# A change to a kernel

A Trainium2 kernel in Tile for eight cores. Each change is traced through the code before it is run; then its result is given, and at the end why.

## The inputs

From the reference program:

~~~python
kernel_name = 'mk_prb_d1_jaxref_r8_c2dca7'
_drawn_inputs = setup_float32
def setup_float32(seed: int=0):
    np.random.seed(seed)
    _w = jnp.asarray
    def _L0_attn_setup():
        import math
        import jax, jax.numpy as jnp
        import numpy as np
        B, S, D, H = (1, 256, 256, 16)
        HD = D // H
        SCALE = HD ** (-0.5)
        EPS = 1e-05
        def _layernorm(y, w, b):
            mu = jnp.mean(y, -1, keepdims=True)
            var = jnp.mean((y - mu) ** 2, -1, keepdims=True)
            return (y - mu) * jax.lax.rsqrt(var + EPS) * w + b
        key = jax.random.key(0)
        ks = jax.random.split(key, 8)
        std = D ** (-0.5)
        return {'x': jax.random.normal(ks[0], (B, S, D), jnp.float32), 'wq': jax.random.normal(ks[1], (D, D), jnp.float32) * std, 'wk': jax.random.normal(ks[2], (D, D), jnp.float32) * std, 'wv': jax.random.normal(ks[3], (D, D), jnp.float32) * std, 'wg': jax.random.normal(ks[4], (D, D), jnp.float32) * std, 'wo': jax.random.normal(ks[5], (D, D), jnp.float32) * std, 'ln_w': jnp.ones((D,), jnp.float32), 'ln_b': jnp.zeros((D,), jnp.float32)}
    _L0_attn_in = _L0_attn_setup()
    def _L0_ffn_setup():
        import jax, jax.numpy as jnp
        import numpy as np
        B, S, H = (1, 64, 256)
        I = 192
        E = 32
        K = 4
        SCALE = 1.8
        key = jax.random.key(0)
        ks = jax.random.split(key, 9)
        init = lambda k, shape: jax.random.normal(k, shape, jnp.float32) * (1.0 / np.sqrt(shape[-1]))
        return {'x': jax.random.normal(ks[0], (B, S, H), jnp.float32), 'router_w': init(ks[1], (E, H)), 'router_b': jnp.zeros((E,), jnp.float32), 'gate_w': init(ks[2], (E, I, H)), 'up_w': init(ks[3], (E, I, H)), 'down_w': init(ks[4], (E, H, I)), 'shared_gate_w': init(ks[5], (I, H)), 'shared_up_w': init(ks[6], (I, H)), 'shared_down_w': init(ks[7], (H, I))}
    _L0_ffn_in = _L0_ffn_setup()
    _d = {'L0_attn_x': _L0_attn_in['x'], 'L0_attn_wq': _L0_attn_in['wq'], 'L0_attn_wk': _L0_attn_in['wk'], 'L0_attn_wv': _L0_attn_in['wv'], 'L0_attn_wg': _L0_attn_in['wg'], 'L0_attn_wo': _L0_attn_in['wo'], 'L0_attn_ln_w': _L0_attn_in['ln_w'], 'L0_attn_ln_b': _L0_attn_in['ln_b'], 'L0_ffn_router_w': _L0_ffn_in['router_w'], 'L0_ffn_router_b': _L0_ffn_in['router_b'], 'L0_ffn_gate_w': _L0_ffn_in['gate_w'], 'L0_ffn_up_w': _L0_ffn_in['up_w'], 'L0_ffn_down_w': _L0_ffn_in['down_w'], 'L0_ffn_shared_gate_w': _L0_ffn_in['shared_gate_w'], 'L0_ffn_shared_up_w': _L0_ffn_in['shared_up_w'], 'L0_ffn_shared_down_w': _L0_ffn_in['shared_down_w']}
    _x0 = _d['L0_attn_x']
    _d['L0_attn_x'] = jax.random.normal(jax.random.fold_in(jax.random.key(0), 1), (2, 512, 256), dtype=_x0.dtype)
    del _x0
    return _d
def setup_float32(seed=0):
    import zlib
    import numpy as np
    out = dict(_drawn_inputs(seed))
    spreads = {'L0_attn_ln_w': (1.0, 0.2), 'L0_attn_ln_b': (0.0, 0.1), 'L0_ffn_router_b': (0.0, 0.1)}
    factors = {}
    for name, (base, spread) in spreads.items():
        noise = np.random.default_rng([zlib.crc32(name.encode()), seed]).standard_normal(out[name].shape)
        drawn = base * np.exp(spread * noise) if base else spread * noise
        out[name] = jnp.asarray(drawn.astype(out[name].dtype))
    for name, factor in factors.items():
        out[name] = (out[name] * factor).astype(out[name].dtype)
    return out
def setup_inputs():
    return {k: jnp.asarray(v).astype(jnp.bfloat16) for k, v in setup_float32(0).items()}
~~~

## The kernel

This version passes the check below. Lines that stand in the diff are not repeated here, as marked.

~~~python
# ... lines 1 to 4 stand in the diff
from concourse import mybir
BF = mybir.dt.bfloat16
F32 = mybir.dt.float32
ACT = mybir.ActivationFunctionType
ALU = mybir.AluOpType
SH = ("core_a", "core_b", "hbm")
GROUP = [list(range(8))]
NE, CAP, EPS = 32, 32, 1e-5
def input_shard_spec():
    return {
        "L0_ffn_gate_w": (SH, None, None),
        "L0_ffn_up_w": (SH, None, None),
        "L0_ffn_down_w": (SH, None, None),
    }
def _consts():
    p = np.arange(128)
# ... lines 21 to 28 stand in the diff
    t = np.arange(128)
    dq = np.zeros((128, 2, 128))
    dke = np.zeros((128, 2, 128))
    dko = np.zeros((128, 2, 128))
    for m in range(2):
        h = (m * 128 + p) // 16
        g = gam[h][:, None]
        dq[:, m] = g ** t[None, :] * 0.25
        dk = g ** (-t[None, :].astype(np.float64))
# ... lines 38 to 44 stand in the diff
    dw = np.zeros((4, 128, 3, 16))
    for c in range(4):
        for i in range(3):
            if i < c:
                dist = (c * 128 - (i * 128 + p)).astype(np.float64)
                dw[c, :, i, :] = gam[None, :] ** dist[:, None]
    bf = ml_dtypes.bfloat16
    return first.astype(bf), second.astype(bf), dw.reshape(4, 128, 48).astype(np.float32)
def kernel(tc, ins, outs):
    nc = tc.nc
    x = ins["L0_attn_x"].rearrange("b s d -> (b s) d")
    out = outs[0].rearrange("b s d -> (b s) d")
    c1, c2, dwn = _consts()
    c1d = nc.inline_tensor(c1, name="kc_first")
    c2d = nc.inline_tensor(c2, name="kc_second")
# ... lines 60 to 196 stand in the diff
            for h in range(2):
                for jj in range(2):
                    j = jp * 2 + jj
                    nc.tensor.matmul(
                        g[:, h * 256 + jj * 128:h * 256 + jj * 128 + 128],
                        lhsT=xn[:, j, h * 128:(h + 1) * 128], rhs=disp[:, j].rearrange("p e c -> p (e c)"),
                        start=True, stop=True,
# ... lines 204 to 272 stand in the diff
        pt = PS(BF)
        for r in range(8):
# ... lines 275 to 280 stand in the diff
        nc.vector.tensor_copy(xa[:, 0:1, :], xn[:, bass.ds(pid_v, 1), :])
        nc.vector.tensor_copy(xa[:, 1:4, :], xn[:, bass.ds((pid_v // 4) * 4, 3), :])
        tp = PS(BF)
        for k in range(2):
            for i in range(4):
                nc.tensor.transpose(tp[:, (k * 4 + i) * 128:(k * 4 + i + 1) * 128], xa[:, i, k * 128:(k + 1) * 128], ident)
        xTa = T([128, 2, 4, 128], name="xTa")
        nc.scalar.copy(xTa[:].rearrange("p k i t -> p (k i t)"), tp[:])
        qk = PS()
        for q, w in enumerate((wq, wkv)):
            for m in range(2):
                for k in range(2):
                    nc.tensor.matmul(qk[:, q * 256 + m * 128:q * 256 + m * 128 + 128], lhsT=w[:, k, m * 128:(m + 1) * 128], rhs=xTa[:, k, 0, :], start=k == 0, stop=k == 1)
        qs = T([128, 256], name="qs")
        ke = T([128, 256], name="ke")
        ko = T([128, 256], name="ko")
        nc.vector.tensor_tensor(out=qs[:], in0=qk[:, 0:256], in1=dq, op=ALU.mult)
        nc.vector.tensor_tensor(out=ke[:], in0=qk[:, 256:512], in1=dke, op=ALU.mult)
        nc.vector.tensor_tensor(out=ko[:], in0=qk[:, 256:512], in1=dko, op=ALU.mult)
        pv = PS()
        for k in range(2):
            nc.tensor.matmul(pv[:, 0:256], lhsT=xTa[:, k, 0, :], rhs=wkv[:, k, 256:512], start=k == 0, stop=k == 1)
        vo = T([128, 256], name="vo")
        nc.scalar.copy(vo[:], pv[:, 0:256])
        kp = T([128, 3, 256], name="kp")
        vp = T([128, 3, 256], name="vp")
        for i in range(3):
            pk = PS()
            for k in range(2):
                nc.tensor.matmul(pk[:], lhsT=xTa[:, k, 1 + i, :], rhs=wkv[:, k, :], start=k == 0, stop=k == 1)
            nc.vector.tensor_tensor(
                out=kp[:, i, :].rearrange("p (h d) -> p h d", d=16), in0=pk[:, 0:256].rearrange("p (h d) -> p h d", d=16),
                in1=dw[:, i * 16:(i + 1) * 16].unsqueeze(2).to_broadcast([128, 16, 16]), op=ALU.mult,
            )
            nc.scalar.copy(vp[:, i, :], pk[:, 256:512])
        ss = T([128, 2, 128], name="ss")
        for m in range(2):
            pS = PS()
            for i in range(3):
                nc.tensor.matmul(pS[:, 0:128], lhsT=kp[:, i, m * 128:(m + 1) * 128], rhs=vp[:, i, m * 128:(m + 1) * 128], start=i == 0, stop=i == 2)
            nc.vector.tensor_tensor(out=ss[:, m, :], in0=pS[:, 0:128], in1=blkm, op=ALU.mult)
        at = T([128, 4, 4, 128], name="at")
        for b in range(4):
            sc = PS()
            for m in range(2):
                for par, kx in enumerate((ke, ko)):
                    n = m * 2 + par
                    nc.tensor.matmul(
                        sc[:, n * 128:(n + 1) * 128], lhsT=kx[b * 32:(b + 1) * 32, m * 128:(m + 1) * 128],
                        rhs=qs[b * 32:(b + 1) * 32, m * 128:(m + 1) * 128], start=True, stop=True,
                    )
            nc.vector.tensor_tensor(
                out=at[:, b], in0=sc[:].rearrange("p (n t) -> p n t", n=4),
                in1=causal.unsqueeze(1).to_broadcast([128, 4, 128]), op=ALU.mult,
            )
        yst = T([128, 2, 6], F32, name="yst")
        pys = []
        for m in range(2):
            y = PS()
            pys.append(y)
            nc.tensor.matmul(y[:, 0:128], lhsT=qs[:, m * 128:(m + 1) * 128], rhs=ss[:, m, :], start=True, stop=False)
            for hh in range(8):
                h = m * 8 + hh
                nc.tensor.matmul(
                    y[:, hh * 16:(hh + 1) * 16], lhsT=at[:, hh // 2, m * 2 + hh % 2, :], rhs=vo[:, h * 16:(h + 1) * 16],
                    start=False, stop=hh == 7,
                )
            nc.vector.bn_stats(out=yst[:, m, :], in_=y[:, 0:128])
        ymv = T([128, 2], F32, name="ymv")
        nc.vector.bn_aggr(out=ymv[:], in_=yst[:].rearrange("p m s -> p (m s)"))
        yv = T([128, 1], F32, name="yv")
        yr = T([128, 1], F32, name="yr")
        nc.vector.tensor_scalar(out=yv[:], in0=ymv[:, 1:2], scalar1=EPS, scalar2=None, op0=ALU.add)
        nc.gpsimd.tensor_tensor(out=yr[:], in0=yv[:], in1=nhalf[:, 0:1], op=ALU.pow)
        yn = T([128, 256], name="yn")
        for m in range(2):
            nc.vector.tensor_scalar(out=yn[:, m * 128:(m + 1) * 128], in0=pys[m][:, 0:128], scalar1=ymv[:, 0:1], scalar2=yr[:], op0=ALU.subtract, op1=ALU.mult)
        pg = PS()
        for m in range(2):
            for k in range(2):
                nc.tensor.matmul(pg[:, m * 128:(m + 1) * 128], lhsT=wg[:, k, m * 128:(m + 1) * 128], rhs=xTa[:, k, 0, :], start=k == 0, stop=k == 1)
        gT = T([128, 256], name="gT")
        nc.scalar.activation(out=gT[:], in_=pg[:, 0:256], func=ACT.Silu)
        ty = PS(BF)
        for m in range(2):
            nc.tensor.transpose(ty[:, m * 128:(m + 1) * 128], yn[:, m * 128:(m + 1) * 128], ident)
        zl = T([128, 256], name="zl")
        zT = T([128, 256], name="zT")
# ... lines 369 to 403 stand in the diff
~~~

## The check

Each version is built for the chip and then run in the instruction-level simulator with its race detector on. The run must end, and the outputs must be finite and agree with the reference within bounds. A version can fail by a data race, a semaphore race, a deadlock, NaN or inf, wrong values, a read of memory that it has not written, or a refusal by the build. The simulator fills memory that was never written with NaN and refuses most reads of bytes that still belong to an earlier tile. Tile gives a tile its slot at its first write; tiles of one tag take their slots in the order in which the code first writes them, while other ready work may be reordered; a deadlock over slots is found when the kernel is built.

## Change 1, to the kernel above

~~~diff
--- before.py
+++ after.py
@@ -1,4 +1,5 @@
 import math
+from contextlib import ExitStack
 import numpy as np
 import ml_dtypes
 import concourse.bass as bass
@@ -21,8 +22,7 @@
     tri = (p[:, None] < p[None, :]).astype(np.float32)
     causal = (p[:, None] <= p[None, :]).astype(np.float32)
     ident = np.eye(128, dtype=np.float32)
-    iota1 = np.broadcast_to(np.arange(1, CAP + 1, dtype=np.float32), (128, CAP))
-    ones = np.full((128, 128), 1.0, np.float32)
+    iota1 = np.broadcast_to(np.arange(CAP, dtype=np.float32) - 256.0, (128, CAP))
     blk = (p[:, None] // 16 == p[None, :] // 16).astype(np.float32)
     lin = np.linspace(np.float32(math.log(1 / 32)), np.float32(math.log(1 / 64)), 16)
     gam = 1.0 - np.exp(lin.astype(np.float64))
@@ -38,7 +38,7 @@
         ev = (h % 2 == 0)[:, None]
         dke[:, m] = dk * ev
         dko[:, m] = dk * (~ev)
-    first = np.concatenate([tri, ident, ones, iota1], 1)
+    first = np.concatenate([tri - 256.0 * ident, iota1], 1)
     second = np.concatenate(
         [causal, blk, dq.reshape(128, 256), dke.reshape(128, 256), dko.reshape(128, 256)], 1
     )
@@ -60,137 +60,150 @@
     dwd = nc.inline_tensor(dwn, name="kc_prev")
     with (
         tc.sbuf_pool(name="sb", bufs=1) as sb,
-        tc.psum_pool(name="pp", bufs=7) as pp,
+        tc.psum_pool(name="pp", bufs=6) as pp,
         tc.psum_pool(name="pf", bufs=1) as pf,
+        ExitStack() as stack,
     ):
         def T(shape, dt=BF, name=None):
             return sb.tile(shape, dt, name=name)
         def PS(dt=F32):
             return pp.tile([128, 512 if dt == F32 else 1024], dt, name="ps", tag="ps")
-        pid_sp = nc.sync.partition_id()
+        def V(out, in0, in1, op):
+            return nc.vector.tensor_tensor(out=out, in0=in0, in1=in1, op=op)
         pid_v = nc.vector.partition_id()
         pid_g = nc.gpsimd.partition_id()
         xs = T([128, 8, 256], name="xs")
         xr = x.rearrange("(n p) d -> p n d", p=128)
         nc.sync.dma_start(out=xs[:, 0:4, :], in_=xr[:, 0:4, :])
         nc.sync.dma_start(out=xs[:, 4:8, :], in_=xr[:, 4:8, :])
-        rwT = T([128, 2, NE], name="rwT")
-        nc.sync.dma_start_transpose(out=rwT[:], in_=ins["L0_ffn_router_w"][:, :])
-        xT = T([128, 2, 1024], name="xT")
-        nc.sync.dma_start_transpose(out=xT[:], in_=x)
+        rw = T([NE, 256], name="rw")
+        nc.scalar.dma_start(out=rw[:], in_=ins["L0_ffn_router_w"][:, :])
+        bb = T([128, NE], name="bb")
+        nc.scalar.dma_start(out=bb[:], in_=ins["L0_ffn_router_b"][:].partition_broadcast(128))
         k1 = T([128, c1.shape[1]], name="k1")
         nc.scalar.dma_start(out=k1[:], in_=c1d[:, :])
-        bb = T([128, NE], name="bb")
-        nc.scalar.dma_start(out=bb[:], in_=ins["L0_ffn_router_b"][:].partition_broadcast(128))
-        tri, ident, ones = k1[:, 0:128], k1[:, 128:256], k1[:, 256:384]
-        iota1 = k1[:, 384:384 + CAP]
-        wq = T([128, 2, 256], name="wq")
-        wkv = T([128, 2, 512], name="wkv")
-        wg = T([128, 2, 256], name="wg")
-        wo = T([128, 2, 256], name="wo")
+        tri, iota1 = k1[:, 0:128], k1[:, 128:128 + CAP]
         gu = T([128, 2, 2, 768], name="gu")
         dA = T([128, 1024], name="dA")
         dB = T([128, 1024], name="dB")
-        sgu = T([128, 2, 2, 192], name="sgu")
-        sdA = T([128, 256], name="sdA")
-        sdB = T([128, 256], name="sdB")
+        wg = T([128, 2, 256], name="wg")
+        wo = T([128, 2, 256], name="wo")
         tr = nc.sync.dma_start_transpose
-        tr(out=wkv[:, :, 0:256], in_=ins["L0_attn_wk"][:, :])
-        tr(out=wkv[:, :, 256:512], in_=ins["L0_attn_wv"][:, :])
-        tr(out=wq[:], in_=ins["L0_attn_wq"][:, :])
-        tr(out=gu[:, 0], in_=ins["L0_ffn_gate_w"].rearrange("e i h -> (e i) h"))
-        tr(out=gu[:, 1], in_=ins["L0_ffn_up_w"].rearrange("e i h -> (e i) h"))
+        tr(out=gu[:, 1], in_=ins["L0_ffn_gate_w"].rearrange("e i h -> (e i) h"))
+        tr(out=gu[:, 0], in_=ins["L0_ffn_up_w"].rearrange("e i h -> (e i) h"))
         dwr = ins["L0_ffn_down_w"].rearrange("e h i -> (e h) i")
         tr(out=dA[:].unsqueeze(1), in_=dwr[:, 0:128])
         tr(out=dB[:].unsqueeze(1), in_=dwr[:, 64:192])
         tr(out=wg[:], in_=ins["L0_attn_wg"][:, :])
         tr(out=wo[:], in_=ins["L0_attn_wo"][:, :])
-        tr(out=sgu[:, 0], in_=ins["L0_ffn_shared_gate_w"][:, :])
-        tr(out=sgu[:, 1], in_=ins["L0_ffn_shared_up_w"][:, :])
-        tr(out=sdA[:].unsqueeze(1), in_=ins["L0_ffn_shared_down_w"][:, 0:128])
-        tr(out=sdB[:].unsqueeze(1), in_=ins["L0_ffn_shared_down_w"][:, 64:192])
+        wn = T([128, 3, 2, 256], name="wn")
+        for i, n in enumerate(("wq", "wk", "wv")):
+            nc.scalar.dma_start(out=wn[:, i], in_=ins["L0_attn_" + n].rearrange("(b p) d -> p b d", p=128))
+        ones = T([128, 128], name="ones")
+        nc.gpsimd.memset(ones[:], 1.0)
+        ident = T([128, 128], name="ident")
+        nc.gpsimd.affine_select(out=ident[:], in_=ones[:], pattern=[[-1, 128]], compare_op=ALU.is_equal, fill=0.0, base=0, channel_multiplier=1)
+        ident = ident[:]
+        epst = T([128, 1], F32, name="epst")
+        nc.gpsimd.memset(epst[:], EPS)
+        nhalf = T([128, 1], F32, name="nhalf")
+        nc.gpsimd.memset(nhalf[:], -0.5)
+        hA = T([128, 4, 2, 128], name="hA")
+        hB = T([128, 4, 2, 128], name="hB")
+        nc.gpsimd.memset(hB[0:64].rearrange("p e c s -> p (e c s)"), 0.0)
         k2 = T([128, c2.shape[1]], name="k2")
-        nc.scalar.dma_start(out=k2[:], in_=c2d[:, :])
+        nc.gpsimd.dma_start(out=k2[:], in_=c2d[:, :])
         causal, blkm = k2[:, 0:128], k2[:, 128:256]
         dq, dke, dko = k2[:, 256:512], k2[:, 512:768], k2[:, 768:1024]
         dw = T([128, 48], F32, name="dw")
-        nc.sync.dma_start(out=dw[:].unsqueeze(1), in_=dwd[bass.ds(pid_sp % 4, 1), :, :].rearrange("c p f -> p c f"))
+        nc.gpsimd.dma_start(out=dw[:].unsqueeze(1), in_=dwd[bass.ds(pid_g % 4, 1), :, :].rearrange("c p f -> p c f"))
+        sgn = T([96, 2, 2, 256], name="sgn")
+        nc.gpsimd.dma_start(out=sgn[:, 0], in_=ins["L0_ffn_shared_gate_w"].rearrange("(b p) d -> p b d", p=96))
+        nc.gpsimd.dma_start(out=sgn[:, 1], in_=ins["L0_ffn_shared_up_w"].rearrange("(b p) d -> p b d", p=96))
+        sdn = T([128, 2, 192], name="sdn")
+        nc.gpsimd.dma_start(out=sdn[:], in_=ins["L0_ffn_shared_down_w"].rearrange("(b p) i -> p b i", p=128))
         lnw = T([128, 2], name="lnw")
         lnb = T([128, 2], name="lnb")
-        nc.scalar.dma_start(out=lnw[:], in_=ins["L0_attn_ln_w"].rearrange("(m p) -> p m", p=128), allow_slow_non_contiguous=True)
-        nc.scalar.dma_start(out=lnb[:], in_=ins["L0_attn_ln_b"].rearrange("(m p) -> p m", p=128), allow_slow_non_contiguous=True)
-        nhalf = T([128, 16], F32, name="nhalf")
-        nc.gpsimd.memset(nhalf[:], -0.5)
-        ebase = T([128, NE], F32, name="ebase")
-        nc.gpsimd.memset(ebase[:], math.e)
+        nc.gpsimd.dma_start(out=lnw[:], in_=ins["L0_attn_ln_w"].rearrange("(m p) -> p m", p=128), allow_slow_non_contiguous=True)
+        nc.gpsimd.dma_start(out=lnb[:], in_=ins["L0_attn_ln_b"].rearrange("(m p) -> p m", p=128), allow_slow_non_contiguous=True)
+        warm = T([128, 1], F32, name="warm")
+        nc.scalar.activation(out=warm[:], in_=epst[:], func=ACT.Sqrt)
+        rt = PS(BF)
+        for k in range(2):
+            nc.tensor.transpose(rt[:, k * NE:(k + 1) * NE], rw[:, k * 128:(k + 1) * 128], ident[0:NE, 0:NE])
+        rwT = T([128, 2, NE], name="rwT")
+        nc.vector.tensor_copy(rwT[:].rearrange("p k e -> p (k e)"), rt[:, 0:2 * NE])
         wb = PS()
         for k in range(2):
-            nc.tensor.matmul(wb[:, 0:NE], lhsT=ones, rhs=rwT[:, k, :], start=k == 0, stop=k == 1)
-        wbs = T([128, NE], F32, name="wbs")
-        nc.vector.tensor_scalar(out=wbs[:], in0=wb[:, 0:NE], scalar1=-1.0 / 256, scalar2=None, op0=ALU.mult)
+            nc.tensor.matmul(wb[:, 0:NE], lhsT=ones[:], rhs=rwT[:, k, :], start=k == 0, stop=k == 1)
         wc = T([128, 2, NE], F32, name="wc")
         wch = T([128, 2, NE], name="wch")
         wcl = T([128, 2, NE], name="wcl")
-        nc.vector.tensor_tensor(out=wc[:], in0=rwT[:], in1=wbs[:].unsqueeze(1).to_broadcast([128, 2, NE]), op=ALU.add)
+        for k in range(2):
+            nc.vector.scalar_tensor_tensor(out=wc[:, k], in0=wb[:, 0:NE], scalar=-1.0 / 256, in1=rwT[:, k], op0=ALU.mult, op1=ALU.add)
         nc.vector.tensor_copy(wch[:], wc[:])
-        nc.vector.tensor_tensor(out=wcl[:], in0=wc[:], in1=wch[:], op=ALU.subtract)
+        V(wcl[:], wc[:], wch[:], ALU.subtract)
+        xT = T([128, 2, 2, 512], name="xT")
         st = T([128, 8, 6], F32, name="st")
-        for j in range(8):
-            nc.vector.bn_stats(out=st[:, j, :], in_=xs[:, j, :])
-        me, mo = st[:, :, 1], st[:, :, 4]
-        ve, vo_ = st[:, :, 2], st[:, :, 5]
-        dif = T([128, 8], F32, name="dif")
-        qv = T([128, 8], F32, name="qv")
+        mv = T([128, 8, 2], F32, name="mv")
+        std = T([128, 8], F32, name="std")
         rstd = T([128, 8], F32, name="rstd")
         nmr = T([128, 8], F32, name="nmr")
-        nc.vector.tensor_tensor(out=dif[:], in0=me, in1=mo, op=ALU.subtract)
-        nc.vector.tensor_tensor(out=qv[:], in0=ve, in1=vo_, op=ALU.add)
-        nc.vector.tensor_tensor(out=dif[:], in0=dif[:], in1=dif[:], op=ALU.mult)
-        nc.vector.scalar_tensor_tensor(out=qv[:], in0=qv[:], scalar=1.0 / 64, in1=dif[:], op0=ALU.mult, op1=ALU.add)
-        nc.vector.tensor_scalar(out=qv[:], in0=qv[:], scalar1=0.25, scalar2=EPS, op0=ALU.mult, op1=ALU.add)
-        nc.gpsimd.tensor_tensor(out=rstd[:], in0=qv[:], in1=nhalf[:, 0:8], op=ALU.pow)
-        nc.vector.tensor_tensor(out=nmr[:], in0=me, in1=mo, op=ALU.add)
-        nc.vector.scalar_tensor_tensor(out=nmr[:], in0=nmr[:], scalar=-0.5, in1=rstd[:], op0=ALU.mult, op1=ALU.mult)
-        lg = PS()
-        for j in range(8):
-            for i, w in enumerate((wch, wcl)):
-                for k in range(2):
-                    nc.tensor.matmul(
-                        lg[:, j * NE:(j + 1) * NE], lhsT=xT[:, k, j * 128:(j + 1) * 128], rhs=w[:, k, :],
-                        start=(i == 0 and k == 0), stop=(i == 1 and k == 1),
-                    )
-        ls = T([128, 8, NE], F32, name="ls")
+        zs = T([128, 8, NE], F32, name="zs")
         m8 = T([128, 8, 8], F32, name="m8")
-        for j in range(8):
-            nc.vector.scalar_tensor_tensor(
-                out=ls[:, j, :], in0=lg[:, j * NE:(j + 1) * NE], scalar=rstd[:, j:j + 1], in1=bb[:],
-                op0=ALU.mult, op1=ALU.add,
-            )
-            nc.vector.max(out=m8[:, j, :], in_=ls[:, j, :])
         mk = T([128, 8, NE], name="mk")
-        nc.vector.tensor_tensor(out=mk[:], in0=ls[:], in1=m8[:, :, 3:4].to_broadcast([128, 8, NE]), op=ALU.is_ge)
-        pos = PS()
-        nc.tensor.matmul(pos[:, 0:256], lhsT=tri, rhs=mk[:].rearrange("p j e -> p (j e)"), start=True, stop=True)
-        pm = T([128, 8, NE], name="pm")
-        nc.vector.scalar_tensor_tensor(
-            out=pm[:].rearrange("p j e -> p (j e)"), in0=pos[:, 0:256], scalar=1.0,
-            in1=mk[:].rearrange("p j e -> p (j e)"), op0=ALU.add, op1=ALU.mult,
-        )
         disp = T([128, 8, 4, CAP], name="disp")
+        xn = T([128, 8, 256], name="xn")
+        pos = pf.tile([128, 512], F32, name="pos")
         for hf in range(2):
             j0 = hf * 4
-            nc.vector.tensor_tensor(
-                out=disp[:, j0:j0 + 4],
-                in0=pm[:, j0:j0 + 4, bass.ds(pid_v * 4, 4)].unsqueeze(3).to_broadcast([128, 4, 4, CAP]),
-                in1=iota1.unsqueeze(1).unsqueeze(1).to_broadcast([128, 4, 4, CAP]),
-                op=ALU.is_equal,
-            )
-        xn = T([128, 8, 256], name="xn")
-        for j in range(8):
-            nc.vector.tensor_scalar(
-                out=xn[:, j, :], in0=xs[:, j, :], scalar1=rstd[:, j:j + 1], scalar2=nmr[:, j:j + 1],
-                op0=ALU.mult, op1=ALU.add,
-            )
+            tx = PS(BF)
+            for k in range(2):
+                for j in range(4):
+                    nc.tensor.transpose(tx[:, (k * 4 + j) * 128:(k * 4 + j + 1) * 128], xs[:, j0 + j, k * 128:(k + 1) * 128], ident)
+            nc.scalar.copy(xT[:, hf].rearrange("p k t -> p (k t)"), tx[:])
+            for j in range(j0, j0 + 4):
+                nc.vector.bn_stats(out=st[:, j, :], in_=xs[:, j, :])
+                nc.vector.bn_aggr(out=mv[:, j, :], in_=st[:, j, :])
+            nc.scalar.activation(out=std[:, j0:j0 + 4], in_=mv[:, j0:j0 + 4, 1], func=ACT.Sqrt, bias=epst[:])
+            lg = PS()
+            for j in range(4):
+                for i, w in enumerate((wch, wcl)):
+                    for k in range(2):
+                        nc.tensor.matmul(
+                            lg[:, j * NE:(j + 1) * NE], lhsT=xT[:, hf, k, j * 128:(j + 1) * 128], rhs=w[:, k, :],
+                            start=(i == 0 and k == 0), stop=(i == 1 and k == 1),
+                        )
+            zh = zs[:, j0:j0 + 4, :]
+            V(zh, std[:, j0:j0 + 4].unsqueeze(2).to_broadcast([128, 4, NE]), bb[:].unsqueeze(1).to_broadcast([128, 4, NE]), ALU.mult)
+            V(zh, zh, lg[:, 0:4 * NE].rearrange("p (j e) -> p j e", e=NE), ALU.add)
+            for j in range(j0, j0 + 4):
+                nc.vector.max(out=m8[:, j, :], in_=zs[:, j, :])
+            V(mk[:, j0:j0 + 4], zh, m8[:, j0:j0 + 4, 3:4].to_broadcast([128, 4, NE]), ALU.is_ge)
+            ph = pos[:, hf * 128:(hf + 1) * 128]
+            nc.tensor.matmul(ph, lhsT=tri, rhs=mk[:, j0:j0 + 4].rearrange("p j e -> p (j e)"), start=True, stop=True)
+            p3 = ph.rearrange("p (j e) -> p j e", e=NE)
+            for c in range(2):
+                V(
+                    disp[:, j0 + 2 * c:j0 + 2 * c + 2],
+                    p3[:, 2 * c:2 * c + 2, bass.ds(pid_v * 4, 4)].unsqueeze(3).to_broadcast([128, 2, 4, CAP]),
+                    iota1.unsqueeze(1).unsqueeze(1).to_broadcast([128, 2, 4, CAP]), ALU.is_equal,
+                )
+            nc.vector.reciprocal(rstd[:, j0:j0 + 4], std[:, j0:j0 + 4])
+            nc.vector.scalar_tensor_tensor(out=nmr[:, j0:j0 + 4], in0=mv[:, j0:j0 + 4, 0], scalar=-1.0, in1=rstd[:, j0:j0 + 4], op0=ALU.mult, op1=ALU.mult)
+            for j in range(j0, j0 + 4):
+                if j % 2:
+                    nc.scalar.activation(out=xn[:, j, :], in_=xs[:, j, :], func=ACT.Identity, scale=rstd[:, j:j + 1], bias=nmr[:, j:j + 1])
+                else:
+                    nc.gpsimd.tensor_scalar(
+                        out=xn[:, j, :], in0=xs[:, j, :], scalar1=rstd[:, j:j + 1], scalar2=nmr[:, j:j + 1],
+                        op0=ALU.mult, op1=ALU.add,
+                    )
+        wtab = T([128, 1], F32, name="wtab")
+        nc.scalar.activation(out=wtab[:], in_=std[:, 7:8], func=ACT.Silu)
+        ghi = T([128, 2, 4, 128], name="ghi")
+        for q in (1, 0):
+            nc.gpsimd.tensor_copy(ghi[:, :, :, q * 64:(q + 1) * 64], gu[:, q].rearrange("p k (e i) -> p k e i", e=4)[:, :, :, 128:192])
         xg = T([128, 2, 8, 4, CAP], name="xg")
         for jp in range(4):
             g = PS()
@@ -204,69 +217,73 @@
                     )
             dst = xg[:, :, jp * 2:jp * 2 + 2].rearrange("p h j e c -> p h (j e c)")
             src = g[:].rearrange("p (h n) -> p h n", h=2)
-            if jp % 2:
+            if jp == 3:
                 nc.vector.tensor_copy(dst, src)
             else:
                 nc.scalar.copy(dst, src)
+        recv = T([128, 8, 256], name="recv")
+        og = T([128, 8, 256], name="og")
         ys = T([128, 8, 256], name="ys")
-        hA = T([128, 4, 2, 128], name="hA")
-        hB = T([128, 4, 2, 128], name="hB")
         s1 = T([128, 4, 256], name="s1")
         s2 = T([128, 4, 256], name="s2")
+        cc = stack.enter_context(tc.collective(replica_groups=GROUP, shared_outs=[recv[:], og[:]], sems=3))
         for e in range(4):
             rhs = [xg[:, k, :, e, :] for k in range(2)]
             pgu = PS()
             phi = PS()
-            for q in range(2):
+            for q in (1, 0):
                 for k in range(2):
                     nc.tensor.matmul(pgu[:, q * 256:(q + 1) * 256], lhsT=gu[:, q, k, e * 192:e * 192 + 128], rhs=rhs[k], start=k == 0, stop=k == 1)
-            for q in range(2):
-                for k in range(2):
-                    nc.tensor.matmul(phi[64:128, q * 256:(q + 1) * 256], lhsT=gu[:, q, k, e * 192 + 128:e * 192 + 192], rhs=rhs[k], start=k == 0, stop=k == 1)
-            nc.scalar.activation(out=s1[:, e, :], in_=pgu[:, 0:256], func=ACT.Silu)
+            for k in range(2):
+                nc.tensor.matmul(phi[:, 0:256], lhsT=ghi[:, k, e, :], rhs=rhs[k], start=k == 0, stop=k == 1)
+            nc.scalar.activation(out=s1[:, e, :], in_=pgu[:, 256:512], func=ACT.Silu)
             nc.scalar.activation(out=s2[64:128, e, :], in_=phi[64:128, 0:256], func=ACT.Silu)
-            for hx, s, pu, lo in ((hA, s1, pgu, 0), (hB, s2, phi, 64)):
-                nc.vector.tensor_tensor(
-                    out=hx[lo:128, e].rearrange("p ch (j a) -> p j ch a", a=16),
-                    in0=s[lo:128, e, :].rearrange("p (j ch a) -> p j ch a", ch=2, a=16),
-                    in1=pu[lo:128, 256:512].rearrange("p (j ch a) -> p j ch a", ch=2, a=16), op=ALU.mult,
+            for hx, s, pu, lo in ((hA, s1, pgu[:, 0:256], 0), (hB, s2, phi[0:64, 0:256], 64)):
+                V(
+                    hx[lo:128, e].rearrange("p ch (j a) -> p j ch a", a=16),
+                    s[lo:128, e, :].rearrange("p (j ch a) -> p j ch a", ch=2, a=16),
+                    pu.rearrange("p (j ch a) -> p j ch a", ch=2, a=16), ALU.mult,
                 )
             py = PS()
             for ch in range(2):
                 o = py[:, ch * 256:(ch + 1) * 256]
                 nc.tensor.matmul(o, lhsT=hA[:, e, ch, :], rhs=dA[:, e * 256:(e + 1) * 256], start=True, stop=False)
-                nc.tensor.matmul(o, lhsT=hB[64:128, e, ch, :], rhs=dB[64:128, e * 256:(e + 1) * 256], start=False, stop=True)
+                nc.tensor.matmul(o, lhsT=hB[:, e, ch, :], rhs=dB[:, e * 256:(e + 1) * 256], start=False, stop=True)
             dst = ys[:, e * 2:e * 2 + 2, :].rearrange("p b f -> p (b f)")
             if e % 2:
                 nc.vector.tensor_copy(dst, py[:])
             else:
                 nc.scalar.copy(dst, py[:])
-        recv = T([128, 8, 256], name="recv")
-        with tc.collective(replica_groups=GROUP, shared_outs=[recv[:]], sems=1) as cc:
-            (rs,) = cc.sems
-            inc = cc.remote_dma_broadcast_einops(recv[:], ys[:], remote_sem=rs, rearrange="R (S a) b f -> S (b a) R f")
-            cc.wait_inc(rs, inc, acquire=[recv[:]])
+            if e % 2:
+                hp = e // 2
+                src, dst = ys[:, hp * 4:hp * 4 + 4, :], recv[hp * 64:hp * 64 + 64]
+                inc = cc.remote_dma_broadcast_einops(dst, src, remote_sem=cc.sems[hp], rearrange="R (S a) b f -> S (b a) R f")
+                cc.wait_inc(cc.sems[hp], inc, acquire=[dst])
         lo = T([128, NE], F32, name="lo")
-        pmo = T([128, NE], name="pmo")
+        pmo = T([128, NE], F32, name="pmo")
+        ro = T([128, 1], F32, name="ro")
         mo8 = T([128, 8], F32, name="mo8")
-        nc.vector.tensor_copy(lo[:].unsqueeze(1), ls[:, bass.ds(pid_v, 1), :])
-        nc.vector.tensor_copy(pmo[:].unsqueeze(1), pm[:, bass.ds(pid_v, 1), :])
+        nc.vector.tensor_copy(lo[:].unsqueeze(1), zs[:, bass.ds(pid_v, 1), :])
+        nc.vector.tensor_copy(pmo[:], pos[:, bass.ds(pid_v * NE, NE)])
+        nc.vector.tensor_copy(ro[:], rstd[:, bass.ds(pid_v, 1)])
         nc.vector.max(out=mo8[:], in_=lo[:])
-        nc.vector.tensor_scalar(out=lo[:], in0=lo[:], scalar1=mo8[:, 0:1], scalar2=None, op0=ALU.subtract)
+        nc.vector.tensor_scalar(out=lo[:], in0=lo[:], scalar1=mo8[:, 0:1], scalar2=ro[:], op0=ALU.subtract, op1=ALU.mult)
+        th = T([128, NE], F32, name="th")
+        nc.scalar.activation(out=th[:], in_=lo[:], func=ACT.Tanh, scale=0.5)
+        den = T([128, NE], F32, name="den")
+        nc.vector.tensor_scalar(out=den[:], in0=th[:], scalar1=-1.0, scalar2=1.0, op0=ALU.mult, op1=ALU.add)
+        nc.vector.reciprocal(den[:], den[:])
         ex = T([128, NE], F32, name="ex")
-        nc.gpsimd.tensor_tensor(out=ex[:], in0=ebase[:], in1=lo[:], op=ALU.pow)
+        nc.vector.scalar_tensor_tensor(out=ex[:], in0=th[:], scalar=1.0, in1=den[:], op0=ALU.add, op1=ALU.mult)
         exm = T([128, NE], F32, name="exm")
         ssum = T([128, 1], F32, name="ssum")
-        nc.vector.scalar_tensor_tensor(out=exm[:], in0=pmo[:], scalar=0.0, in1=ex[:], op0=ALU.is_gt, op1=ALU.mult, accum_out=ssum[:])
+        nc.vector.scalar_tensor_tensor(out=exm[:], in0=pmo[:], scalar=0.0, in1=ex[:], op0=ALU.is_lt, op1=ALU.mult, accum_out=ssum[:])
         rsum = T([128, 1], F32, name="rsum")
         nc.vector.reciprocal(rsum[:], ssum[:])
         cmb = T([128, NE], name="cmb")
         nc.vector.tensor_scalar(out=cmb[:], in0=exm[:], scalar1=rsum[:], scalar2=1.8, op0=ALU.mult, op1=ALU.mult)
         po = T([128, NE, CAP], name="po")
-        nc.vector.tensor_tensor(
-            out=po[:], in0=pmo[:].unsqueeze(2).to_broadcast([128, NE, CAP]),
-            in1=iota1.unsqueeze(1).to_broadcast([128, NE, CAP]), op=ALU.is_equal,
-        )
+        V(po[:], pmo[:].unsqueeze(2).to_broadcast([128, NE, CAP]), iota1.unsqueeze(1).to_broadcast([128, NE, CAP]), ALU.is_equal)
         pw = T([128, NE, CAP], name="pw")
         nc.gpsimd.tensor_tensor(out=pw[:], in0=po[:], in1=cmb[:].unsqueeze(2).to_broadcast([128, NE, CAP]), op=ALU.mult)
         pwf = pw[:].rearrange("p e c -> p (e c)")
@@ -275,6 +292,13 @@
             nc.tensor.transpose(pt[:, r * 128:(r + 1) * 128], pwf[:, r * 128:(r + 1) * 128], ident)
         pwT = T([128, 1024], name="pwT")
         nc.scalar.copy(pwT[:], pt[:])
+        wqkv = T([128, 2, 768], name="wqkv")
+        for k in range(2):
+            wt = PS(BF)
+            for i in range(6):
+                nc.tensor.transpose(wt[:, i * 128:(i + 1) * 128], wn[:, i // 2, i % 2, k * 128:(k + 1) * 128], ident)
+            nc.scalar.copy(wqkv[:, k, :], wt[:, 0:768])
+        wq, wkv = wqkv[:, :, 0:256], wqkv[:, :, 256:768]
         xo = T([128, 256], name="xo")
         nc.gpsimd.tensor_copy(xo[:].unsqueeze(1), xs[:, bass.ds(pid_g, 1), :])
         xa = T([128, 4, 256], name="xa")
@@ -369,35 +393,43 @@
         for m in range(2):
             nc.vector.tensor_scalar(out=zl[:, m * 128:(m + 1) * 128], in0=ty[:, m * 128:(m + 1) * 128], scalar1=lnw[:, m:m + 1], scalar2=lnb[:, m:m + 1], op0=ALU.mult, op1=ALU.add)
         nc.vector.tensor_tensor(out=zT[:], in0=zl[:], in1=gT[:], op=ALU.mult)
+        sgu = T([128, 2, 2, 2, 96], name="sgu")
+        wt = PS(BF)
+        for k in range(2):
+            for q in range(2):
+                for i in range(2):
+                    n = (k * 2 + q) * 2 + i
+                    nc.tensor.transpose(wt[:, n * 96:(n + 1) * 96], sgn[:, q, i, k * 128:(k + 1) * 128], ident[0:96, 0:96])
+        nc.scalar.copy(sgu[:].rearrange("p k q b i -> p (k q b i)"), wt[:, 0:768])
+        sd = T([96, 2, 256], name="sd")
+        wt = PS(BF)
+        for i in range(2):
+            for h in range(2):
+                nc.tensor.transpose(wt[0:96, (i * 2 + h) * 128:(i * 2 + h + 1) * 128], sdn[:, h, i * 96:(i + 1) * 96], ident)
+        nc.vector.tensor_copy(sd[:].rearrange("p b h -> p (b h)"), wt[0:96, 0:512])
         psg = PS()
-        psh = PS()
         for q in range(2):
-            for k in range(2):
-                nc.tensor.matmul(psg[:, q * 128:(q + 1) * 128], lhsT=sgu[:, q, k, 0:128], rhs=xTa[:, k, 0, :], start=k == 0, stop=k == 1)
-        for q in range(2):
-            for k in range(2):
-                nc.tensor.matmul(psh[64:128, q * 128:(q + 1) * 128], lhsT=sgu[:, q, k, 128:192], rhs=xTa[:, k, 0, :], start=k == 0, stop=k == 1)
-        sA = T([128, 128], name="sA")
-        sB = T([128, 128], name="sB")
-        hsA = T([128, 128], name="hsA")
-        hsB = T([128, 128], name="hsB")
-        nc.scalar.activation(out=sA[:], in_=psg[:, 0:128], func=ACT.Silu)
-        nc.scalar.activation(out=sB[64:128, :], in_=psh[64:128, 0:128], func=ACT.Silu)
-        nc.vector.tensor_tensor(out=hsA[:], in0=sA[:], in1=psg[:, 128:256], op=ALU.mult)
-        nc.vector.tensor_tensor(out=hsB[64:128, :], in0=sB[64:128, :], in1=psh[64:128, 128:256], op=ALU.mult)
+            for i in range(2):
+                n = q * 2 + i
+                for k in range(2):
+                    nc.tensor.matmul(psg[0:96, n * 128:(n + 1) * 128], lhsT=sgu[:, k, q, i, :], rhs=xTa[:, k, 0, :], start=k == 0, stop=k == 1)
+        sA = T([96, 256], name="sA")
+        hs = T([96, 256], name="hs")
+        nc.scalar.activation(out=sA[:], in_=psg[0:96, 0:256], func=ACT.Silu)
+        V(hs[:], sA[:], psg[0:96, 256:512], ALU.mult)
         fin = pf.tile([128, 256], F32, name="fin")
         nc.tensor.matmul(fin[:], lhsT=ident, rhs=xo[:], start=True, stop=False)
-        nc.tensor.matmul(fin[:], lhsT=hsA[:], rhs=sdA[:], start=False, stop=False)
-        nc.tensor.matmul(fin[:], lhsT=hsB[64:128, :], rhs=sdB[64:128, :], start=False, stop=False)
+        for i in range(2):
+            nc.tensor.matmul(fin[:], lhsT=hs[:, i * 128:(i + 1) * 128], rhs=sd[:, i, :], start=False, stop=False)
         for m in range(2):
             nc.tensor.matmul(fin[:], lhsT=zT[:, m * 128:(m + 1) * 128], rhs=wo[:, m, :], start=False, stop=False)
-        for r in range(8):
-            nc.tensor.matmul(fin[:], lhsT=pwT[:, r * 128:(r + 1) * 128], rhs=recv[:, r, :], start=False, stop=r == 7)
+        for hp in range(2):
+            q = slice(hp * 64, hp * 64 + 64)
+            for r in range(8):
+                nc.tensor.matmul(fin[:], lhsT=pwT[q, r * 128:(r + 1) * 128], rhs=recv[q, r, :], start=False, stop=hp == 1 and r == 7)
         ob = T([128, 256], name="ob")
         nc.vector.tensor_copy(ob[:], fin[:])
-        og = T([128, 8, 256], name="og")
-        with tc.collective(replica_groups=GROUP, shared_outs=[og[:]], sems=1) as cc:
-            (rs,) = cc.sems
-            inc = cc.remote_dma_broadcast_einops(og[:], ob[:], remote_sem=rs, repeat="R p f -> S p R f")
-            cc.wait_inc(rs, inc, acquire=[og[:]])
+        inc = cc.remote_dma_broadcast_einops(og[:], ob[:], remote_sem=cc.sems[2], repeat="R p f -> S p R f")
+        cc.wait_inc(cc.sems[2], inc, acquire=[og[:]])
+        stack.close()
         nc.sync.dma_start(out=out.rearrange("(n p) d -> p n d", p=128), in_=og[:])
~~~

### Trace

1. The diff in order.
 - Constants: `first` becomes `tri - 256*ident` plus `iota1` = c-256, 160 columns; `ones` and `ident` are now built on chip.
 - Pools: `pp` goes from 7 to 6 bufs; `pf` gains `pos` beside `fin`; an `ExitStack` is added.
 - Loads: `rw`, `wn`, `sgn`, `sdn` arrive untransposed; `k2`, `dw`, `lnw`, `lnb` move to the gpsimd queue; `gu` swaps gate and up.
 - Router: PE transposes of `xs` in two halves, `std` by Sqrt, `zs` replaces `ls`, `pos` stays in PSUM, and `pm` goes.
 - `xn` is split between ScalarE and GpSimd; `ghi` packs the high rows of up and gate.
 - Experts: `phi` becomes one full-width group, `hB` is zero padded, and the exchange goes in two halves within one collective of three semaphores.
 - Combine weights: exp is made from Tanh; `pmo` is F32.
 - `wqkv`, `sgu`, `sd` come from PE transposes; shared expert in 96-row blocks; `fin` reads `recv` in two 64-row halves; the `og` send uses `sems[2]`.

2. PSUM space. Tag `ps` takes 6 banks; `pos` and `fin` are separate tags of `pf` at one bank each. 6+1+1 = 8, exactly the eight banks that the Trainium skill's PSUM page gives.
 Can six slots cycle? Early order is `rt, wb, tx, lg, tx, lg, g...`; each is drained by a copy or vector op needing no later `ps` tile. An expert holds `pgu, phi, py`. `pys` holds two through `yn`, and `pg` and `ty` follow. No holder waits on a seventh tile.

3. On-chip constants. `affine_select` with pattern -1 and channel multiplier 1 keeps ones where p-i = 0, so `ident` is the identity. It is rebound to `ident[:]`, so `ident[0:NE, 0:NE]` and `ident[0:96, 0:96]` are APs. `ones` is read as `ones[:]`. `nhalf` shrinks to one column; the remaining pow reads `nhalf[:, 0:1]`. `ebase`, `pm` and `ls` have no printed reader left.

4. Router weights. `rw` [32,256] transposes into `rt[:, 0:32]` and `rt[:, 32:64]`, giving the layout the DMA transpose gave. `wc` = -sum/256 + `rwT`, with one PSUM and one SBUF input. For `xT`, block (k*4+j)*128 of `tx` becomes `xT[:, hf, k, j*128]`, which is what the lg matmul reads. The 1024 bf16 columns fill one 2 KiB bank.

5. Is selection unchanged? `zs` = x·wc + std*bb is the old logit times std, and std > 0 keeps order. `bn_aggr` gives mean at 0 and variance at 1; Sqrt takes bias `epst`, an F32 column set by memset. The Sqrt table error is small relative to the value, which changes only the bias term by about one part in 10^5. A flipped near-tie is possible but not shown.

6. Positions. out[t,e] = sum over p<t of mk minus 256*mk[t,e]. A first selected token gives -256, which matches `iota1[0]`; the 32nd gives -225. Unselected gives 0..127 and never matches. Integers up to 256 in magnitude are exact in bf16. `is_lt` 0 picks the selected entries.
 Does the hf=1 matmul into `pos` with start=True lose hf=0? It clears bits, not data, by the Trainium skill's PSUM page, and hf=0 is a finished group. Reads `pid_v*NE` reach column 255 at core 7, written by hf=1. `disp` takes at most [2,4,32] free dims at j0+2c, covering j 0..7.

7. Scale and shift. `rstd` is the reciprocal of `std`; `nmr` = -mean*rstd. Odd j runs on ScalarE, even j on GpSimd, all in SBUF; eight rows of `xn` are written.

8. Expert operands. `gu[:, 1]` is gate, `gu[:, 0]` is up. `ghi` columns 0:64 are up rows 128..191, and 64:128 are gate. So `pgu[:, 256:512]` through Silu is gate and `pgu[:, 0:256]` is up; `phi[64:128]` is gate and `phi[0:64]` is up.
 The product for `hB` reads `s2[64:128]` in SBUF and `phi[0:64]` in PSUM. Can the quadrant hang occur? The VectorE page defines it for two SBUF tensor inputs; here there is one, and one PSUM input is allowed.
 `hB[0:64]` is zeroed by memset; `dB[0:64]` holds down columns 64..127, finite, so the padding adds 0.

9. Exchange. At e=1, hp=0 sends `ys[:, 0:4]`: S=8, a=16, b=4, giving 64 rows, matching `recv[0:64]`. At e=3, hp=1 sends `ys[:, 4:8]` to `recv[64:128]`. Row (b a) = e*32+ch*16+a = e*32+c, the order of `pwf`. The e=2 writes touch `ys[:, 4:6]`, disjoint from the first send.
 Each transfer has its own semaphore: 0, 1 and 2, so no wait can be met by another's increment. Deadlock? Every core issues its hp send before waiting on it, and its inputs need no later message. `og` and `recv` have no local writer, so early arrivals overwrite nothing.
 Crossbar transposes all precede the sends, and Tile serialises the two.

10. Combine. With t = tanh(lo/2), (1+t)/(1-t) = exp(lo); lo ≤ 0 keeps 1-t in [1,2]. `lo` is scaled by `ro`, so it is the old logit difference. Finite. GpSimd's `pw` multiply reads SBUF only.

11. Attention weights. `wn[:, i//2, i%2, k*128:...]` transposed lands at i*128: q 0..255, k 256..511, v 512..767. Slices `wq` and `wkv` match. Writers precede `qk` in code.

12. Shared expert. n = (k*2+q)*2+i orders `sgu` as [k,q,b,96], 768 columns. `psg[0:96]` has gate in 0:256 and up in 256:512. `sd` is [96,i,h] from 512 columns. Contraction 96 over two blocks covers 192. All read partitions are written.

13. `fin`. One start (ident × `xo`), one stop (hp=1, r=7). The halves use `pwT[0:64]` and `pwT[64:128]` with the same bank as output. Is this a collision? The skill's PSUM page records that two TensorE writes from different row tiles of one tiling mode into one bank × quadrant raise an error on the chip, and Tile gives such a pair queue order only. hp=0, r=7 and hp=1, r=0 are such neighbours, at 256 columns. Nothing printed orders them beyond the queue. The old kernel mixed full-height matmuls with `hsB[64:128]` in this bank, which is not two row tiles of one mode. Whether the simulator models this pair is not visible, so the suspicion stays open. The sums are right if the matmuls complete in program order, as the TensorE page states.

14. Forecast. Values, shapes, banks, semaphores and legality all close. The one live hazard is the pair of row tiles in `fin`: it would be a PSUM conflict, possible rather than shown under this check. The riskiest access is therefore `pwT[q, ...]` into `fin`; numerically it is closed by the single `start=True` on the ident matmul and in-order completion. A pass is the more likely outcome, with the bank conflict as runner-up.

Verdict before the run: it passes the check (chance of passing: 63 in 100).

### Result

The version failed with a data race.

~~~text
concourse.bass_interp.WorkerRaceCondition: Worker process crashed during simulation: 1 (exit code 1), 2 (exit code 1), 4 (exit code 1), 5 (exit code 1), 6 (exit code 1), 8 (exit code 1)
Worker 1 raised bass_rust.PsumBankConflict: PSUM bank conflict (core 0): PE WRITE(fin_624) and the earlier PE WRITE(fin_624) both use PSUM bank 7, partitions 0-31, and nothing orders them: the earlier instruction is PE instruction #466 and engine PE is only synchronized with PE instructions through #442. PSUM collision: two Tensor Engine matmuls from different row tiles (stationary operands at SBUF partitions 0 and 64, tiling mode 64x128) write the same PSUM bank quadrant (partitions 0-127 and 0-127) without ordering. The PE array runs different row tiles of one tiling mode concurrently; on tr [cut]
Prior Instruction I-637 :  PE Matmult out=[dt.float32@fin_624_set:[[256, 128], [1, 256]]] in=[dt.bfloat16@recv_318_set+1792:[[2048, 64], [1, 256]], dt.bfloat16@pwT_438_set+896:[[1024, 64], [1, 128]]] start_tensor_calc=False stop_tensor_calc=False tile_size=(64, 128) tile_position=(0, 0) ldweights=False  layer=timed_kernel
Current Instruction I-638 :  PE Matmult wait:S[DMAHOSTGEN2_88]>=16 out=[dt.float32@fin_624_set:[[256, 128], [1, 256]]] in=[dt.bfloat16@recv_318_set+131072:[[2048, 64], [1, 256]], dt.bfloat16@pwT_438_set+65536:[[1024, 64], [1, 128]]] start_tensor_calc=False stop_tensor_calc=False tile_size=(64, 128) tile_position=(64, 0) ldweights=False  layer=timed_kernel
Prior Instruction Traceback:
File "kernel.py", line 429, in kernel
nc.tensor.matmul(fin[:], lhsT=pwT[q, r * 128:(r + 1) * 128], rhs=recv[q, r, :], start=False, stop=hp == 1 and r == 7)
~~~

## Why change 1 failed

Another version passed the same check. Against the failing version:

~~~diff
--- before.py
+++ after.py
@@ -423,12 +423,15 @@
             nc.tensor.matmul(fin[:], lhsT=hs[:, i * 128:(i + 1) * 128], rhs=sd[:, i, :], start=False, stop=False)
         for m in range(2):
             nc.tensor.matmul(fin[:], lhsT=zT[:, m * 128:(m + 1) * 128], rhs=wo[:, m, :], start=False, stop=False)
-        for hp in range(2):
+        fin2 = PS()
+        for hp, f in enumerate((fin[:], fin2[:, 0:256])):
             q = slice(hp * 64, hp * 64 + 64)
             for r in range(8):
-                nc.tensor.matmul(fin[:], lhsT=pwT[q, r * 128:(r + 1) * 128], rhs=recv[q, r, :], start=False, stop=hp == 1 and r == 7)
+                nc.tensor.matmul(f, lhsT=pwT[q, r * 128:(r + 1) * 128], rhs=recv[q, r, :], start=hp == 1 and r == 0, stop=r == 7)
+        fs = T([128, 256], F32, name="fs")
+        nc.scalar.copy(fs[:], fin[:])
         ob = T([128, 256], name="ob")
-        nc.vector.tensor_copy(ob[:], fin[:])
+        V(ob[:], fs[:], fin2[:, 0:256], ALU.add)
         inc = cc.remote_dma_broadcast_einops(og[:], ob[:], remote_sem=cc.sems[2], repeat="R p f -> S p R f")
         cc.wait_inc(cc.sems[2], inc, acquire=[og[:]])
         stack.close()
~~~

The change splits the last accumulation into `fin` by rows: `q = slice(hp * 64, hp * 64 + 64)`, with `lhsT=pwT[q, ...]` and `rhs=recv[q, r, :]`. That gives 64-row matmuls in two row tiles, (0, 0) and (64, 0) of tiling mode 64x128, all writing `fin` in one bank. The message names the neighbours: I-637 reads `recv_318_set+1792` (hp=0, r=7), I-638 reads `recv_318_set+131072` (hp=1, r=0). Tile leaves two TensorE instructions with queue order only. I-638 waits on `DMAHOSTGEN2_88`, not on I-637; the earlier write is PE #466 while PE is synchronised only through #442.

The deciding rule is in the message and the Trainium skill's PSUM page: different row tiles of one mode must not write one bank × quadrant unordered.

The repair sends hp=1 to `fin2 = PS()` with its own `start`, and adds both on VectorE through `fs`. `fin` and `fin2` live together, so they hold different banks. This removes the overlap; it is a cure.

On the chip the pair is a hazard too: the PSUM page measures error 1004 for such pairs at 4 or more fp32 columns, and these write 256. This kernel on a chip: not run.

The trace in hindsight. Step 13 found the fault: "hp=0, r=7 and hp=1, r=0 are such neighbours, at 256 columns. Nothing printed orders them beyond the queue." It then left the matter open because "Whether the simulator models this pair is not visible". The check as printed lists a data race among the failures, and the PSUM page calls the overlap an error, so the step had enough to forecast a data race. Its fallback, "The sums are right if the matmuls complete in program order", is no defence: the PSUM page lists this pair as an error although MATMULs complete in program order.

Step 14 repeated that, and called the pair "possible rather than shown", though nothing but queue order holds the pair. Its "Values, shapes, banks, semaphores and legality all close" is false for banks: the bank of `fin` was the open matter of step 13.

Step 13's contrast with the old kernel holds: there only `hsB[64:128, :]` was a row tile in `fin`, between full-height matmuls. Step 2's count of eight banks is right. In step 3 `nhalf` is fine.

To carry over. When a change splits a contraction over partitions into 64-row slices that start at 0 and 64, check that the row tiles do not write one PSUM bank × quadrant unordered; queue order on TensorE does not separate them.
